# A change to a kernel

A Trainium2 kernel in raw Bass. Each change is traced through the code before it is run; then its result is given, and at the end why.

## The inputs

From the reference program:

~~~python
kernel_name = 'mk_flamingo_gated_d1_seqx_r2_9e9e82'
~~~

The reference program's inputs, by name, type and shape:

~~~text
x: float32 [32, 256, 512]
ctx_1024: float32 [32, 256, 512]
g_xattn: float32 [1]
g_ffn: float32 [1]
L0_xattn_w_q: float32 [512, 512]
L0_xattn_b_q: float32 [512]
L0_xattn_w_k: float32 [512, 512]
L0_xattn_b_k: float32 [512]
L0_xattn_w_v: float32 [512, 512]
L0_xattn_b_v: float32 [512]
L0_xattn_w_o: float32 [512, 512]
L0_xattn_b_o: float32 [512]
L0_ffn_weight: float32 [512, 512]
L0_ffn_bias: float32 [512]
~~~

## The kernel

This version passes the check below. Parts that the changes do not touch are left out, as marked.

~~~python
from contextlib import ExitStack
import concourse.bass as bass
from concourse import mybir
F32 = mybir.dt.float32
F32R = mybir.dt.float32r
BF16 = mybir.dt.bfloat16
F8 = mybir.dt.float8e4
ALU = mybir.AluOpType
ACT = mybir.ActivationFunctionType
AX = mybir.AxisListType
P = 128
HEADS = 16
# ... lines 13 to 18 left out
TIE = 2.0 ** -20
SLOTS = HEADS
# ... lines 21 to 33 stand in the diff
ADD_SLOT = 14
WSCALE_SLOT = 8
ROUND_SLOT = 11
# ... lines 37 to 44 stand in the diff
    T = S // P
    KC = D // P
    DK = D // HEADS
    NB = D // FP6_BLOCK
    SCALE = -float(DK) ** -0.5
    STEPS = B + STAGES - 1
# ... lines 51 to 62 stand in the diff
        return not isinstance(n, int) or n > 0
    with ExitStack() as es:
        def sb(name, shape, dt=F32):
            return es.enter_context(nc.sbuf_tensor(name, shape, dt))
        def pb(name):
            return es.enter_context(nc.psum_tensor(name, [P, 512], F32))
        def sem(name):
            return es.enter_context(nc.semaphore(name))
# ... lines 71 to 76 left out
        gate = sb("gate", [P, 2])
        bias_q = sb("bias_q", [P, KC])
        bias_k = sb("bias_k", [P, KC])
# ... lines 80 to 86 stand in the diff
        aT_lo = sb("aT_lo", [P, KC, S], F32R)
        cT_hi = sb("cT_hi", [P, KC, S], F32R)
        cT_lo = sb("cT_lo", [P, KC, S], F32R)
        q_hi = sb("q_hi", [P, 2, S], F32R)
        q_lo = sb("q_lo", [P, 2, S], F32R)
        k_hi = sb("k_hi", [P, 2, S], F32R)
        k_lo = sb("k_lo", [P, 2, S], F32R)
# ... lines 94 to 100 stand in the diff
        den = sb("den", [P, 2, T, HEADS])
# ... lines 102 to 109 stand in the diff
        var1 = sb("var1", [P, T])
        rstd1 = sb("rstd1", [P, T])
        stats2 = sb("stats2", [P, T, 6])
        mom2 = sb("mom2", [P, T, 2])
        var2 = sb("var2", [P, T])
        rstd2 = sb("rstd2", [P, T])
        amax = sb("amax", [P, T * NB])
        blk = sb("blk", [P, T * NB])
        blk_inv = sb("blk_inv", [P, T * NB])
        blk_up = sb("blk_up", [P, T * NB])
        free = all_probs[:, :, :].rearrange("p h k -> p (h k)")
# ... lines 121 to 140 stand in the diff
        whi_ok = sem("whi_ok")
        wlo_ok = sem("wlo_ok")
# ... lines 143 to 147 left out
        bv_lo_ok = sem("bv_lo_ok")
        addo_done = sem("addo_done")
# ... lines 150 to 156 stand in the diff
        va1 = sem("va1")
        rs1 = sem("rs1")
        xn_ok = sem("xn_ok")
        xb_ok = sem("xb_ok")
        st2, mo2, va2, rs2 = sem("st2"), sem("mo2"), sem("va2"), sem("rs2")
        done = {k: sem(f"{k}_done") for k in ("xT", "cT", "dT", "q", "k", "v", "o", "f")}
        hi_ok = {k: sem(f"{k}_hi_ok") for k in ("xT", "cT", "dT", "q", "k", "oT")}
        left = {k: sem(f"{k}_left") for k in ("xT", "cT", "dT", "q", "k", "v", "o", "f")}
        s_done = sem("s_done")
        max_ok = sem("max_ok")
# ... lines 167 to 170 left out
        pT_even = sem("pT_even")
        pT_odd = sem("pT_odd")
        av_done = sem("av_done")
        olo_ok = sem("olo_ok")
# ... lines 175 to 181 left out
        xf_ok = sem("xf_ok")
        def batch_of(t, b):
            return t[bass.ds(b, 1), :, :].rearrange("o (t p) d -> p (o t) d", p=P)
# ... lines 185 to 189 left out
            return b.rearrange("(c p) -> p c", p=P)
        def across(b):
# ... lines 192 to 198 stand in the diff
                    if at(i, WEIGHT_SLOTS[w][0]) and slot == its_slot:
                        yield KC * n + c, w, c
        def place(ph, lag):
            return (ph - lag) % X_RING
        def side(ph, lag):
            return (ph - lag) % 2
# ... lines 205 to 224 stand in the diff
            def load_weight(w):
                for n, arrived in enumerate(raw_in[w]):
                    cols = slice(n * D // 2, (n + 1) * D // 2)
                    sp.dma_start(raw[w][:, :, cols],
                                 w_dram[w][:, cols].rearrange("(c p) d -> p c d", p=P)).then_inc(arrived, 16)
            def load_first():
                load_weight("k")
                load_weight("q")
                for t, src in ((gates[:, 0:1], g_xattn), (gates[:, 1:2], g_ffn)):
                    sp.dma_start(t, across(src)).then_inc(small_in, 16)
# ... lines 235 to 243 stand in the diff
                sp.wait_ge(wT_done, KC * (WEIGHTS.index("q") + 1))
                load_weight("o")
            def stack(kind, b, pair):
                dst, sources = (q_stack, (q_hi, q_lo, q_hi)) if kind == "q" else (k_stack, (k_hi, k_hi, k_lo))
                for j in range(GROUP):
                    for r, src in enumerate(sources):
                        h = 2 * GROUP * pair + j
                        sp.dma_start(dst[r * DK:(r + 1) * DK, h:h + GROUP + 1:GROUP, :].bitcast(F32),
                                     src[j * DK:(j + 1) * DK, :, :].bitcast(F32)).then_inc(
# ... lines 253 to 263 stand in the diff
                    sp.dma_start(cs[:, :, :], batch_of(ctx_in, i)).then_inc(c_in, 16)
                if at(i, 0):
                    load_first()
                if at(i, 1):
                    load_last()
                if live(i - 2):
# ... lines 270 to 278 stand in the diff
                        sp.wait_ge(max_ok, HEADS * (b - 1) + HEADS // 2)
                    else:
                        sp.wait_ge(left["k"], 2 * b + 1)
                    stack("k", b, 0)
# ... lines 283 to 290 stand in the diff
            nc.gpsimd.memset(causal[:, :], 0.0).then_inc(consts, 1)
            nc.gpsimd.memset(minus_half[:, :], -0.5).then_inc(consts, 1)
# ... lines 293 to 297 left out
            def divide(b, h, sd):
                pool.wait_ge(rden_ok, HEADS * b + h + 1)
                for t, cols in enumerate((slice(0, P), slice(P, 3 * P))):
                    p = probs[:, h % P_RING, cols]
# ... lines 302 to 325 stand in the diff
                    nc.gpsimd.tensor_tensor(blocks(wf_rows), blocks(wf_rows), wide(wblk_inv, FP6_BLOCK),
                                            ALU.mult).then_inc(wz_ok, 1)
                    pool.wait_ge(w8_ok, 1)
                    nc.gpsimd.tensor_tensor(blocks(wf_rows), blocks(w8_rows), wide(wblk_up, FP6_BLOCK),
                                            ALU.mult).then_inc(wd_ok, 1)
                for s in range(SLOTS):
                    lag, h = (2, s - 1) if s else (3, SLOTS - 1)
                    if live(i - lag):
                        divide(i - lag, h, side(ph, lag))
                    b = i - 1
                    if at(i, 1) and s == XB_SLOTS[0]:
                        pool.wait_ge(add_ok, 2)
                    if s in XB_SLOTS and live(b):
                        pool.wait_ge(xn_ok, 2 * b + 2)
                        xb = xs[:, place(ph, 1), XB_SLOTS.index(s), :]
                        nc.gpsimd.tensor_tensor(xb, xb, add_o[:, :], ALU.add).then_inc(xb_ok, 1)
                    if s == LN1_SLOT + 1 and live(i):
# ... lines 343 to 351 stand in the diff
            pe.wait_ge(ident_ok, 1)
            def three(out, a_hi, a_lo, b_hi, b_lo, chunks=range(KC)):
                for c in chunks:
                    nc.tensor.matmul(out, a_hi(c), b_hi(c), start=c == 0, stop=False)
# ... lines 356 to 361 stand in the diff
                elif w != "f" and c % 2 == 0:
                    pe.wait_ge(raw_in[w][c // 2], 16)
                if u >= len(weight_ps):
                    pe.wait_ge(wlo_ok, u - len(weight_ps) + 1)
                for m in range(KC):
                    last = nc.tensor.transpose(weight_ps[u % len(weight_ps)][:, m * P:(m + 1) * P],
                                               raw[w][:, m, c * P:(c + 1) * P], ident[:, :])
                last.then_inc(wT_done, 1)
# ... lines 370 to 376 stand in the diff
                bank = s_ps[h % 2]
                if h % 8 in (0, 2):
                    pe.wait_ge(stacked["q"][h // 8][h % 8 // 2], STACK_DMAS * 16 * (b + 1))
                    pe.wait_ge(stacked["k"][h // 8][h % 8 // 2], STACK_DMAS * 16 * (b + 1))
                if some(n - 1):
                    pe.wait_ge(max_ok, n - 1)
# ... lines 383 to 385 left out
            def transpose_probs(b, h):
                pe.wait_ge(div_ok, HEADS * b + h + 1)
                if some(n := 8 * b + h // 2):
                    pe.wait_ge(pT_odd if h % 2 else pT_even, n)
                for m in range(3):
# ... lines 391 to 415 stand in the diff
                if kind in ("xT", "cT", "dT"):
                    src = {"xT": xn, "cT": cs, "dT": yz}[kind]
                    if kind == "xT":
                        pe.wait_ge(xn_ok, 2 * b + half + 1)
# ... lines 420 to 423 left out
                    for c in range(KC):
                        last = nc.tensor.transpose(bank[:, c * P:(c + 1) * P], src[:, half, c * P:(c + 1) * P],
                                                   ident[:, :])
                elif kind in ("q", "k"):
# ... lines 428 to 432 left out
                    last = three(bank[:, m * S:(m + 1) * S],
# ... lines 434 to 436 left out
                else:
                    hi, lo, src = {"v": (cT_hi, cT_lo, "cT"), "o": (oT_hi, oT_lo, None),
                                   "f": (aT_hi, aT_lo, "dT")}[kind]
                    if part == 0 and kind == "o":
                        pe.wait_ge(olo_ok, 2 * b + 2)
                    elif part == 0:
                        pe.wait_ge(left[src], 2 * b + half + 1)
                    last = three(bank[:, :], lambda c: hi[:, c, tok], lambda c: lo[:, c, tok],
# ... lines 445 to 455 stand in the diff
                    pe.wait_ge(add_ok, 1)
# ... lines 457 to 470 stand in the diff
                        bias_through_o()
            for_steps(step)
        @block.scalar
        def _(act):
            def weight_hi(u, w, c):
                act.wait_ge(wT_done, u + 1)
                nc.scalar.activation(w_hi[w][:, c, :], weight_ps[u % len(weight_ps)][:, :], ACT.Copy,
                                     scale=weight_scale[w]).then_inc(whi_ok, 1)
            def gates_and_biases():
                act.wait_ge(small_in, 16 * 5)
                nc.scalar.activation(gate[:, :], gates[:, :], ACT.Tanh).then_inc(gate_ok, 1)
                nc.scalar.activation(bias_q[:, :], bias_q[:, :], ACT.Copy, scale=SCALE).then_inc(gate_ok, 1)
                nc.scalar.activation(oT_hi[:, :, 0:P], wide(bias_v[:, :], P), ACT.Copy).then_inc(bv_hi_ok, 1)
                act.wait_ge(gate_ok, 2)
            def exponentials(b, h, sd):
                n = HEADS * b + h
                act.wait_ge(max_ok, n + 1)
                for t, cols in enumerate((slice(0, P), slice(P, 3 * P))):
                    last = nc.scalar.activation(probs[:, h % P_RING, cols], probs[:, h % P_RING, cols], ACT.Exp,
# ... lines 490 to 504 stand in the diff
                            act.wait_ge(stacked[kind][1 - half][e], STACK_DMAS * 16 * n)
                    dst, bias = (q_hi, bias_q) if kind == "q" else (k_hi, bias_k)
                    for m in range(2):
                        last = nc.scalar.activation(dst[:, m, :], bank[:, m * S:(m + 1) * S], ACT.Identity,
                                                    bias=bias[:, 2 * half + m:2 * half + m + 1])
                    last.then_inc(hi_ok[kind], 1)
                else:
                    dst = cT_hi if kind == "cT" else aT_hi
                    if kind == "cT":
                        if some(n := 2 * b):
                            act.wait_ge(done["k"], n)
                            act.wait_ge(done["v"], n)
                    elif kind == "xT":
                        if some(n := 2 * (b - 3) + half + 1):
                            act.wait_ge(done["f"], n)
                    else:
                        act.wait_ge(done["q"], 2 * (min(b + 2, B - 1) if isinstance(b, int) else b + 2) + 2)
                    nc.scalar.activation(dst[:, :, half * P:(half + 1) * P],
                                         bank[:, :].rearrange("p (c k) -> p c k", c=KC),
                                         ACT.Copy).then_inc(hi_ok[kind], 1)
            def to_grid(b, t):
                act.wait_ge(gate_ok, 2)
                act.wait_ge(z_ok[t], b + 1)
                nc.scalar.activation(y8[:, t, :], yz[:, t, :], ACT.Copy, scale=GRID, bias=-TIE * GRID,
                                     saturate=False).then_inc(y8_ok[t], 1)
            def output_hi(b, r):
# ... lines 531 to 555 stand in the diff
                    if at(i, 1) and s == BIAS_SLOT:
                        gates_and_biases()
                    if at(i, 1) and s == ROUND_SLOT:
# ... lines 559 to 567 stand in the diff
            def weight_lo(u, w, c):
                dve.wait_ge(whi_ok, u + 1)
                nc.vector.scalar_tensor_tensor(w_lo[w][:, c, :], weight_ps[u % len(weight_ps)][:, :], weight_scale[w],
# ... lines 571 to 577 stand in the diff
                dve.wait_ge(wscale_ok, 1)
                nc.vector.tensor_scalar(wblk, wmax, 1.0 / FP6_MAX, SCALE_MIN, ALU.mult,
# ... lines 580 to 582 left out
                nc.vector.tensor_scalar(wblk_up, wblk, 1.0 / GRID, None, ALU.mult).then_inc(wscale_ok, 1)
# ... lines 584 to 590 stand in the diff
                dve.wait_ge(bv_hi_ok, 1)
                nc.vector.tensor_tensor(oT_lo[:, :, 0:P], wide(bias_v[:, :], P), oT_hi[:, :, 0:P].bitcast(F32),
                                        ALU.subtract).then_inc(bv_lo_ok, 1)
                dve.wait_ge(gate_ok, 2)
            def maxima(b, h, sd):
# ... lines 596 to 601 left out
                for t, cols in enumerate((slice(0, P), slice(P, 3 * P))):
                    last = nc.vector.tensor_tensor_reduce(
# ... lines 604 to 606 left out
            def moments(n, tiles, src, stats, mom, var, st, mo, va):
                for t in tiles:
                    last = nc.vector.bn_stats(stats[:, t, :], src[:, t, :])
                last.then_inc(st, 1)
                dve.wait_ge(ident_ok, 2)
                dve.wait_ge(st, n)
                for t in tiles:
                    last = nc.vector.bn_aggr(mom[:, t, :], stats[:, t, :])
                last.then_inc(mo, 1)
# ... lines 616 to 623 stand in the diff
                    for m in range(2):
                        last = nc.vector.scalar_tensor_tensor(
                            lo[:, m, :], bank[:, m * S:(m + 1) * S], bias[:, 2 * half + m:2 * half + m + 1],
                            hi[:, m, :].bitcast(F32), ALU.add, ALU.subtract)
                    last.then_inc(left[kind], 1)
# ... lines 629 to 644 stand in the diff
                    tok = slice(half * P, (half + 1) * P)
                    nc.vector.tensor_tensor(lo[:, :, tok], bank[:, :].rearrange("p (c k) -> p c k", c=KC),
                                            hi[:, :, tok].bitcast(F32), ALU.subtract).then_inc(left[kind], 1)
            def reciprocals(b, h, sd):
                dve.wait_ge(p_ok, HEADS * b + h + 1)
# ... lines 650 to 669 stand in the diff
                                        ALU.max).then_inc(blk_ok, 1)
                dve.wait_ge(blk_ok, 2 * b + t + 1)
# ... lines 672 to 677 stand in the diff
                        maxima(i - 2, s, side(ph, 2))
# ... lines 679 to 701 stand in the diff
                        bias_v_lo()
                    if at(i, 1) and s == WSCALE_SLOT:
                        weight_scales()
                    if at(i, 1) and s == ADD_SLOT + 1:
                        added()
# ... lines 707 to 719 stand in the diff
def kernel(**inputs):
# ... lines 721 to 726 left out
    for name in _INS:
        a = _np.ascontiguousarray(inputs[name])
        arrays[f"in_{name}"] = a
        args.append(nc.dram_tensor(f"in_{name}", a.shape, _mybir.dt.from_np(a.dtype), kind="ExternalInput").ap())
# ... lines 731 to 734 left out
~~~

## The check

Each version is built for the chip and then run in the instruction-level simulator with its race detector on. The run must end, and the outputs must be finite and agree with the reference within bounds. A version can fail by a data race, a semaphore race, a deadlock, NaN or inf, wrong values, a read of memory that it has not written, or a refusal by the build. The simulator fills memory that was never written with NaN and refuses most reads of bytes that still belong to an earlier tile.

## Change 1, to the kernel above

~~~diff
--- before.py
+++ after.py
@@ -21,13 +21,14 @@
 GROUP = 4
 PT_LAG = 3
 AV_HEADS = 2 * GROUP
-AV_LAG = 11
-OUT_SLOTS = ((AV_LAG + 1) % SLOTS, (AV_LAG + AV_HEADS + 1) % SLOTS)
+AV_SLOT = 3
+AV_STEPS = 3
 UNITS = [("cT", 0, 1), ("cT", 1, 1), ("q", 1, 2), ("dT", 0, 4), ("k", 0, 1), ("dT", 1, 4), ("f", 0, 4), ("xT", 0, 1),
          ("f", 1, 4), ("xT", 1, 1), ("o", 0, 3), ("o", 1, 3), ("q", 0, 1), ("v", 0, 1), ("k", 1, 1), ("v", 1, 1)]
-BANKS = (0, 1, 2, 0, 1, 2, 0, 1, 2, 0, 1, 2, 0, 1, 0, 2)
+LAST_O = ((1, ("dT", 0)), (4, ("dT", 1)), (4, ("o", 0)), (5, ("o", 1)), (9, ("f", 0)), (10, ("f", 1)))
+BANKS = 4
 PARTS = {"cT": 1, "xT": 1, "dT": 1, "q": 4, "k": 4, "v": 4, "o": 4, "f": 4}
-SLOT_PARTS = (2, 4, 4, 1, 1, 5, 4, 2, 3, 4, 4, 1, 3, 3, 3, 2)
+SLOT_PARTS = (2, 4, 4, 0, 2, 5, 4, 2, 3, 4, 3, 3, 3, 3, 2, 2)
 WEIGHT_SLOTS = {"k": (1, (0, 0, 0, 0)), "q": (1, (0, 0, 0, 0)), "v": (1, (6, 9, 9, 9)), "o": (1, (10, 12, 12, 13)),
                 "f": (1, (13, 14, 14, 14))}
 BIAS_SLOT = 1
@@ -37,8 +38,8 @@
 STAGES = 5
 XB_SLOTS = (9, 12)
 LN1_SLOT = 6
-XN_SLOT = SLOTS - 1
-X_RING = 4
+XN_SLOTS = (2, 3)
+X_RING = 5
 P_RING = 4
 def fused_kernel(nc, x, ctx_in, g_xattn, g_ffn, w_q, b_q, w_k, b_k, w_v, b_v, w_o, b_o, w_f, b_f, out):
     B, S, D = x.shape
@@ -51,12 +52,32 @@
     WEIGHTS = "kqvof"
     w_dram = dict(zip(WEIGHTS, (w_k, w_q, w_v, w_o, w_f)))
     STACK_DMAS = 3 * GROUP // 2
-    assert T == 2 and GROUP * DK == P and KC * GROUP == HEADS and len(UNITS) == len(BANKS)
-    parts = [(u, part) for u, (kind, _, _) in enumerate(UNITS) for part in range(PARTS[kind])]
-    slot_of = [s for s in range(SLOTS) for _ in range(SLOT_PARTS[s])]
-    assert len(parts) == len(slot_of)
+    assert T == 2 and GROUP * DK == P and KC * GROUP == HEADS
     def live(b):
         return not isinstance(b, int) or 0 <= b < B
+    usual = [(u, part) for u, (kind, _, _) in enumerate(UNITS) for part in range(PARTS[kind])]
+    slot_of = [s for s in range(SLOTS) for _ in range(SLOT_PARTS[s])]
+    assert len(usual) == len(slot_of)
+    lag_of = {(kind, half): lag for kind, half, lag in UNITS}
+    work = {}
+    for i in range(STEPS):
+        if i == B + 2:
+            for s, (kind, half) in LAST_O:
+                work.setdefault((i, s), []).extend((kind, half, i - lag_of[kind, half], p) for p in range(PARTS[kind]))
+        else:
+            for (u, part), s in zip(usual, slot_of):
+                kind, half, lag = UNITS[u]
+                if live(i - lag):
+                    work.setdefault((i, s), []).append((kind, half, i - lag, part))
+    taken = []
+    for i in range(STEPS):
+        for s in range(SLOTS):
+            if s == AV_SLOT and live(i - AV_STEPS):
+                taken += [("av", r, i - AV_STEPS) for r in range(2)]
+            taken += [(kind, half, b) for kind, half, b, part in work.get((i, s), ()) if part == 0]
+            if (i, s) == (1, ADD_SLOT):
+                taken.append(("bias", 0, 0))
+    place_of = {who: n for n, who in enumerate(taken)}
     def at(i, n):
         return isinstance(i, int) and i == n
     def some(n):
@@ -80,7 +101,8 @@
         bias_v = sb("bias_v", [P, KC])
         add_o = sb("add_o", [P, D])
         add_f = sb("add_f", [P, D])
-        xs = sb("xs", [P, X_RING, T, D])
+        xs_yz = sb("xs_yz", [P, X_RING + 1, T, D])
+        xs, yz = xs_yz[:, :X_RING], xs_yz[:, X_RING]
         cs = sb("cs", [P, T, D])
         xn = sb("xn", [P, T, D])
         aT_hi = sb("aT_hi", [P, KC, S], F32R)
@@ -94,7 +116,7 @@
         q_stack = sb("q_stack", [3 * DK, HEADS, S], F32R)
         k_stack = sb("k_stack", [3 * DK, HEADS, S], F32R)
         vs = sb("vs", [P, 2, T, D])
-        all_probs = sb("all_probs", [P, P_RING + AV_HEADS, 3 * P])
+        all_probs = sb("all_probs", [P, P_RING + HEADS, 3 * P])
         probs = all_probs[:, :P_RING, :]
         probsT = all_probs[:, P_RING:, :]
         neg_max = sb("neg_max", [P, 2, T, HEADS])
@@ -102,8 +124,6 @@
         rden = sb("rden", [P, 2, T, HEADS])
         oT_hi = sb("oT_hi", [P, KC, S], F32R)
         oT_lo = sb("oT_lo", [P, KC, S], F32R)
-        x1 = sb("x1", [P, 2, T, D])
-        yz = sb("yz", [P, T, D])
         y8 = sb("y8", [P, T, D], F8)
         stats1 = sb("stats1", [P, T, 6])
         mom1 = sb("mom1", [P, T, 2])
@@ -121,20 +141,19 @@
         x_places = xs[:, 2:4].rearrange("p r t d -> p (r t) d")
         raw = {"k": vs[:, :, :, :].rearrange("p n t d -> p (n t) d"), "q": x_places,
                "v": free[:, :KC * D].rearrange("p (c d) -> p c d", c=KC),
-               "o": x_places, "f": x1[:, :, :, :].rearrange("p n t d -> p (n t) d")}
+               "o": x_places, "f": xs_yz[:, X_RING - 1:].rearrange("p r t d -> p (r t) d")}
         wf_rows = raw["f"].rearrange("p c d -> p (c d)")
         w8_rows = free[:, KC * D:KC * D + KC * D // 4].bitcast(F8)
         wmax, wblk, wblk_inv, wblk_up = (free[:, KC * D + KC * D // 4 + n * KC * NB:][:, :KC * NB] for n in range(4))
         weight_scale = {"q": SCALE, "k": 1.0, "v": 1.0, "o": gate[:, 0:1], "f": gate[:, 1:2]}
-        proj = [pb(f"proj{n}") for n in range(max(BANKS) + 1)]
+        proj = [pb(f"proj{n}") for n in range(BANKS)]
         s_ps = [pb(f"s_ps{n}") for n in range(2)]
         pT_ps = [pb(f"pT_ps{n}") for n in range(2)]
-        oT_ps = pb("oT_ps")
         weight_ps = s_ps + pT_ps
         consts = sem("consts")
         ident_ok = sem("ident_ok")
         small_in = sem("small_in")
-        raw_in = {w: [sem(f"raw_{w}_in{n}") for n in range(2)] for w in WEIGHTS if w != "f"}
+        raw_in = {w: [sem(f"raw_{w}_in{n}") for n in range(2)] for w in WEIGHTS}
         added_in = sem("added_in")
         gate_ok = sem("gate_ok")
         wT_done = sem("wT_done")
@@ -150,7 +169,7 @@
         add_ok = sem("add_ok")
         x_in = sem("x_in")
         c_in = sem("c_in")
-        x1_moved = [sem(f"x1_moved{n}") for n in range(2)]
+        out_moved = sem("out_moved")
         stacked = {k: [[sem(f"{k}_stacked{n}_{e}") for e in range(2)] for n in range(2)] for k in "qk"}
         st1 = sem("st1")
         mo1 = sem("mo1")
@@ -192,7 +211,7 @@
             return b.partition_broadcast(P)
         def for_steps(step):
             for i in range(STEPS):
-                step(i, i % X_RING)
+                step(i, i)
         def weight_chunks(i, slot):
             for n, w in enumerate(WEIGHTS):
                 for c, its_slot in enumerate(WEIGHT_SLOTS[w][1]):
@@ -205,20 +224,16 @@
         def transposed_head(i, s):
             lag = 2 if s >= PT_LAG else 3
             return lag, i - lag, (s - PT_LAG) % SLOTS
-        def finished(slot, ago=1):
-            for (u, part), at_slot in zip(parts, slot_of):
-                kind, half, lag = UNITS[u]
-                if at_slot == (slot - ago) % SLOTS and part == PARTS[kind] - 1:
-                    yield u, kind, half, lag + (slot < ago)
-        def bank_before(u, i):
-            bank = BANKS[u]
-            while True:
-                u, i = (u - 1, i) if u else (len(UNITS) - 1, i - 1)
-                if isinstance(i, int) and i < 0:
-                    return None
-                kind, half, lag = UNITS[u]
-                if BANKS[u] == bank and live(i - lag):
-                    return kind, 2 * (i - lag) + half + 1
+        def finished(i, s, ago=1):
+            n = SLOTS * i + s - ago
+            for kind, half, b, part in work.get((n // SLOTS, n % SLOTS), ()):
+                if part == PARTS[kind] - 1:
+                    yield kind, half, b
+        def bank_of(kind, half, b):
+            return proj[place_of[kind, half, b] % BANKS]
+        def bank_before(kind, half, b):
+            n = place_of[kind, half, b] - BANKS
+            return taken[n] if n >= 0 else None
         block = es.enter_context(nc.Block())
         @block.sync
         def _(sp):
@@ -235,9 +250,9 @@
                 for t, src in ((bias_q, b_q), (bias_k, b_k), (bias_v, b_v)):
                     sp.dma_start(t[:, :], column(src), allow_slow_non_contiguous=True).then_inc(small_in, 16)
             def load_last():
-                for n, arrived in enumerate(x1_moved):
-                    sp.dma_start(x1[:, n, :, :], w_f[n * S:(n + 1) * S, :].rearrange("(c p) d -> p c d", p=P)).then_inc(
-                        arrived, 16)
+                for n, arrived in enumerate(raw_in["f"]):
+                    sp.dma_start(raw["f"][:, 2 * n:2 * n + 2, :],
+                                 w_f[n * S:(n + 1) * S, :].rearrange("(c p) d -> p c d", p=P)).then_inc(arrived, 16)
                 load_weight("v")
                 for t, src in ((add_o, b_o), (add_f, b_f)):
                     sp.dma_start(t[:, :], across(src)).then_inc(added_in, 16)
@@ -253,11 +268,17 @@
                                          stacked[kind][pair][j // 2], 16)
             def step(i, ph):
                 if live(i - 2):
+                    if some(n := HEADS * (i - 2)):
+                        sp.wait_ge(max_ok, n)
                     sp.wait_ge(left["k"], 2 * (i - 2) + 2)
                     stack("k", i - 2, 1)
                 if live(i):
-                    if some(n := 2 * i):
-                        sp.wait_ge(xn_ok, n)
+                    if i == 1:
+                        sp.wait_ge(xn_ok, 2)
+                    elif 1 < i < X_RING:
+                        sp.wait_ge(wT_done, KC * len(WEIGHTS))
+                    elif i >= X_RING:
+                        sp.wait_ge(out_moved, 16 * T * (i - X_RING + 1))
                     sp.dma_start(xs[:, place(ph, 0), :, :], batch_of(x, i)).then_inc(x_in, 16)
                     if some(n := 2 * i):
                         sp.wait_ge(done["cT"], n)
@@ -270,9 +291,10 @@
                     sp.wait_ge(left["q"], 2 * (i - 2) + 2)
                     stack("q", i - 2, 1)
                 if live(i - 4):
-                    sp.wait_ge(left["f"], 2 * (i - 4) + 2)
-                    sp.dma_start(batch_of(out, i - 4), x1[:, side(ph, 4), :, :]).then_inc(
-                        x1_moved[side(ph, 4)], 16)
+                    for half in range(T):
+                        sp.wait_ge(left["f"], 2 * (i - 4) + half + 1)
+                        sp.dma_start(out[i - 4, half * P:(half + 1) * P, :], xs[:, place(ph, 4), half, :]).then_inc(
+                            out_moved, 16)
                 b = i - 1
                 if live(b):
                     if some(b):
@@ -283,8 +305,7 @@
                     sp.wait_ge(left["q"], 2 * b + 1)
                     stack("q", b, 0)
             for_steps(step)
-            for n in range(2):
-                sp.wait_ge(x1_moved[n], 16 + 16 * (B // 2))
+            sp.wait_ge(out_moved, 16 * T * B)
         @block.gpsimd
         def _(pool):
             nc.gpsimd.memset(ident[:, :], 0.0).then_inc(consts, 1)
@@ -302,24 +323,25 @@
                     last = nc.gpsimd.tensor_tensor(p, p, rden[:, sd, t, h:h + 1].to_broadcast([P, (1 + t) * P]),
                                                    ALU.mult)
                 last.then_inc(div_ok, 1)
-            def deviation(b, t, _):
+            def deviation(b, t):
                 pool.wait_ge(va2, 2 * b + t + 1)
                 nc.gpsimd.tensor_tensor(rstd2[:, t:t + 1], var2[:, t:t + 1], minus_half[:, t:t + 1],
                                         ALU.pow).then_inc(rs2, 1)
-            def scaled(b, t, _):
+            def scaled(b, t):
                 pool.wait_ge(inv_ok, 2 * b + t + 1)
                 nc.gpsimd.tensor_tensor(blocks(yz[:, t, :]), blocks(yz[:, t, :]),
                                         wide(blk_inv[:, t * NB:(t + 1) * NB], FP6_BLOCK),
                                         ALU.mult).then_inc(z_ok[t], 1)
-            def dequantised(b, t, _):
+            def dequantised(b, t):
                 pool.wait_ge(ident_ok, 2)
                 pool.wait_ge(y8_ok[t], b + 1)
                 nc.gpsimd.tensor_tensor(blocks(yz[:, t, :]), blocks(y8[:, t, :]),
                                         wide(blk_up[:, t * NB:(t + 1) * NB], FP6_BLOCK),
                                         ALU.mult).then_inc(xd_ok, 1)
-            def with_bias(b, t, sd):
+            def with_bias(b, t):
                 pool.wait_ge(y_ok, 2 * b + t + 1)
-                nc.gpsimd.tensor_tensor(x1[:, sd, t, :], x1[:, sd, t, :], add_f[:, :], ALU.add).then_inc(xf_ok, 1)
+                x1 = xs[:, b % X_RING, t, :]
+                nc.gpsimd.tensor_tensor(x1, x1, add_f[:, :], ALU.add).then_inc(xf_ok, 1)
             def step(i, ph):
                 if at(i, 1):
                     pool.wait_ge(wscale_ok, 4)
@@ -343,9 +365,9 @@
                         pool.wait_ge(va1, i + 1)
                         nc.gpsimd.tensor_tensor(rstd1[:, :], var1[:, :], minus_half[:, :], ALU.pow).then_inc(rs1, 1)
                     for ago, stage in ((1, deviation), (4, scaled), (7, dequantised), (9, with_bias)):
-                        for _, kind, half, lag in finished(s, ago):
-                            if kind == "o" and live(i - lag):
-                                stage(i - lag, half, side(ph, lag))
+                        for kind, half, of in finished(i, s, ago):
+                            if kind == "o":
+                                stage(of, half)
             for_steps(step)
         @block.tensor
         def _(pe):
@@ -356,6 +378,14 @@
                     nc.tensor.matmul(out, a_hi(c), b_lo(c), start=False, stop=False)
                     last = nc.tensor.matmul(out, a_lo(c), b_hi(c), start=False, stop=c == KC - 1)
                 return last
+            def free_bank(kind, half, b):
+                before = bank_before(kind, half, b)
+                if before and before[0] == "av":
+                    pe.wait_ge(olo_ok, 2 * before[2] + before[1] + 1)
+                elif before and before[0] == "bias":
+                    pe.wait_ge(add_ok, 1)
+                elif before:
+                    pe.wait_ge(left[before[0]], 2 * before[2] + before[1] + 1)
             def transpose_weight(u, w, c):
                 if w == "f" and c == 0:
                     pe.wait_ge(wd_ok, 1)
@@ -370,7 +400,8 @@
             def bias_through_o():
                 pe.wait_ge(bv_lo_ok, 1)
                 pe.wait_ge(wlo_ok, KC * (WEIGHTS.index("o") + 1))
-                three(oT_ps[:, :], lambda c: oT_hi[:, c, 0:P], lambda c: oT_lo[:, c, 0:P],
+                free_bank("bias", 0, 0)
+                three(bank_of("bias", 0, 0)[:, :], lambda c: oT_hi[:, c, 0:P], lambda c: oT_lo[:, c, 0:P],
                       lambda c: w_hi["o"][:, c, :], lambda c: w_lo["o"][:, c, :]).then_inc(addo_done, 1)
             def scores(b, h):
                 n = HEADS * b + h
@@ -391,25 +422,27 @@
                     last = nc.tensor.transpose(pT_ps[h % 2][:, m * P:(m + 1) * P],
                                                probs[:, h % P_RING, m * P:(m + 1) * P], ident[:, :])
                 last.then_inc(pT_done, 1)
-            def weigh_values(b, r, sd):
-                pe.wait_ge(pT_even, 8 * b + 4 * r + 4)
-                pe.wait_ge(pT_odd, 8 * b + 4 * r + 4)
+            def weigh_values(b, sd):
+                pe.wait_ge(pT_even, 8 * b + 8)
+                pe.wait_ge(pT_odd, 8 * b + 8)
                 pe.wait_ge(left["v"], 2 * b + 2)
-                if some(n := 2 * b + r):
-                    pe.wait_ge(olo_ok, n)
-                for half in range(2):
-                    for kt in range(T):
-                        for j in range(GROUP):
-                            d = (AV_HEADS * r + GROUP * half + j) * DK
-                            last = nc.tensor.matmul(
-                                oT_ps[j * DK:(j + 1) * DK, half * S + kt * P:(half + 1) * S], vs[:, sd, kt, d:d + DK],
-                                probsT[:, GROUP * half + j, 2 * P * kt:2 * P + P * kt], start=kt == 0,
-                                stop=kt == T - 1, tile_position=(0, j * DK))
-                last.then_inc(av_done, 1)
-            def unit(u, part, kind, half, b, i):
-                bank = proj[BANKS[u]]
-                if part == 0 and (before := bank_before(u, i)):
-                    pe.wait_ge(left[before[0]], before[1])
+                for r in range(2):
+                    free_bank("av", r, b)
+                    bank = bank_of("av", r, b)
+                    for half in range(2):
+                        for kt in range(T):
+                            for j in range(GROUP):
+                                h = AV_HEADS * r + GROUP * half + j
+                                last = nc.tensor.matmul(
+                                    bank[j * DK:(j + 1) * DK, half * S + kt * P:(half + 1) * S],
+                                    vs[:, sd, kt, h * DK:(h + 1) * DK],
+                                    probsT[:, h, 2 * P * kt:2 * P + P * kt], start=kt == 0,
+                                    stop=kt == T - 1, tile_position=(0, j * DK))
+                    last.then_inc(av_done, 1)
+            def unit(kind, half, b, part):
+                bank = bank_of(kind, half, b)
+                if part == 0:
+                    free_bank(kind, half, b)
                 if part == 0 and at(b, 0) and kind in WEIGHTS:
                     pe.wait_ge(wlo_ok, KC * (WEIGHTS.index(kind) + 1))
                 tok = slice(half * P, (half + 1) * P)
@@ -445,11 +478,6 @@
                                  lambda c: w_hi[kind][:, c, :], lambda c: w_lo[kind][:, c, :], (part,))
                 if part == PARTS[kind] - 1:
                     last.then_inc(done[kind], 1)
-            def units(i, s):
-                for (u, part), its_slot in zip(parts, slot_of):
-                    kind, half, lag = UNITS[u]
-                    if its_slot == s and live(i - lag):
-                        unit(u, part, kind, half, i - lag, i)
             def step(i, ph):
                 if at(i, 2):
                     pe.wait_ge(wlo_ok, len(WEIGHTS) * KC)
@@ -457,14 +485,13 @@
                 for s in range(SLOTS):
                     if live(i - 2):
                         scores(i - 2, s)
-                    if s % AV_HEADS == AV_LAG % AV_HEADS:
-                        lag = 2 if s >= AV_LAG else 3
-                        if live(i - lag):
-                            weigh_values(i - lag, (s - AV_LAG) // AV_HEADS % 2, side(ph, lag))
+                    if s == AV_SLOT and live(i - AV_STEPS):
+                        weigh_values(i - AV_STEPS, side(ph, AV_STEPS))
                     lag, b, h = transposed_head(i, s)
                     if live(b):
                         transpose_probs(b, h)
-                    units(i, s)
+                    for kind, half, of, part in work.get((i, s), ()):
+                        unit(kind, half, of, part)
                     for chunk in weight_chunks(i, s):
                         transpose_weight(*chunk)
                     if at(i, 1) and s == ADD_SLOT:
@@ -490,15 +517,15 @@
                                                 scale=-1.0, bias=neg_max[:, sd, t, h:h + 1],
                                                 accum_out=den[:, sd, t, h:h + 1])
                 last.then_inc(p_ok, 1)
-            def unit(u, kind, half, b, sd):
-                bank = proj[BANKS[u]]
+            def unit(kind, half, b):
+                bank = bank_of(kind, half, b)
                 if kind in ("o", "f"):
                     return
                 act.wait_ge(done[kind], 2 * b + half + 1)
                 if kind == "v":
                     if some(n := 2 * (b - 1)):
                         act.wait_ge(av_done, n)
-                    nc.scalar.activation(vs[:, sd, half, :], bank[:, :], ACT.Copy).then_inc(left["v"], 1)
+                    nc.scalar.activation(vs[:, side(b, 0), half, :], bank[:, :], ACT.Copy).then_inc(left["v"], 1)
                 elif kind in ("q", "k"):
                     if some(n := b + half):
                         for e in range(2):
@@ -531,25 +558,24 @@
                 act.wait_ge(av_done, 2 * b + r + 1)
                 if some(n := 2 * b):
                     act.wait_ge(done["o"], n)
-                nc.scalar.activation(oT_hi[:, 2 * r:2 * r + 2, :].rearrange("p m s -> p (m s)"), oT_ps[:, :],
+                nc.scalar.activation(oT_hi[:, 2 * r:2 * r + 2, :].rearrange("p m s -> p (m s)"),
+                                     bank_of("av", r, b)[:, :],
                                      ACT.Copy).then_inc(hi_ok["oT"], 1)
             def step(i, ph):
                 for s in range(SLOTS):
-                    for u, kind, half, lag in finished(s):
-                        if live(i - lag):
-                            unit(u, kind, half, i - lag, side(ph, lag))
-                    if s == OUT_SLOTS[1] and live(i - 3):
-                        output_hi(i - 3, 1)
-                    if s == OUT_SLOTS[0] and live(i - 2):
-                        output_hi(i - 2, 0)
+                    for kind, half, of in finished(i, s):
+                        unit(kind, half, of)
+                    if s == AV_SLOT + 1 and live(i - AV_STEPS):
+                        for r in range(2):
+                            output_hi(i - AV_STEPS, r)
                     if live(i - 2):
                         exponentials(i - 2, s, side(ph, 2))
                     lag, b, h = transposed_head(i, s)
                     if live(b) and h % 2:
                         act.wait_ge(pT_done, HEADS * b + h + 1)
-                        if some(n := 2 * b + h // AV_HEADS):
-                            act.wait_ge(av_done, n)
-                        nc.scalar.activation(probsT[:, h % AV_HEADS, :], pT_ps[1][:, 0:3 * P],
+                        if some(b):
+                            act.wait_ge(av_done, 2 * (b - 1) + h // AV_HEADS + 1)
+                        nc.scalar.activation(probsT[:, h, :], pT_ps[1][:, 0:3 * P],
                                              ACT.Copy).then_inc(pT_odd, 1)
                     for chunk in weight_chunks(i, s - 1):
                         weight_hi(*chunk)
@@ -559,9 +585,9 @@
                         act.wait_ge(wz_ok, 1)
                         nc.scalar.activation(w8_rows, wf_rows, ACT.Copy, scale=GRID, bias=-TIE * GRID,
                                              saturate=False).then_inc(w8_ok, 1)
-                    for _, kind, half, lag in finished(s, 6):
-                        if kind == "o" and live(i - lag):
-                            to_grid(i - lag, half)
+                    for kind, half, of in finished(i, s, 6):
+                        if kind == "o":
+                            to_grid(of, half)
             for_steps(step)
         @block.vector
         def _(dve):
@@ -571,7 +597,7 @@
                                                w_hi[w][:, c, :].bitcast(F32), ALU.mult,
                                                ALU.subtract).then_inc(wlo_ok, 1)
             def weight_scales():
-                for arrived in x1_moved:
+                for arrived in raw_in["f"]:
                     dve.wait_ge(arrived, 16)
                 nc.vector.tensor_reduce(wmax, blocks(wf_rows), AX.X, ALU.max,
                                         apply_absolute_value=True).then_inc(wscale_ok, 1)
@@ -584,7 +610,7 @@
             def added():
                 dve.wait_ge(added_in, 16 * 2)
                 dve.wait_ge(addo_done, 1)
-                nc.vector.scalar_tensor_tensor(add_o[:, :], add_o[:, :], gate[:, 0:1], oT_ps[:, :], ALU.mult,
+                nc.vector.scalar_tensor_tensor(add_o[:, :], add_o[:, :], gate[:, 0:1], bank_of("bias", 0, 0)[:, :], ALU.mult,
                                                ALU.add).then_inc(add_ok, 1)
                 nc.vector.tensor_scalar(add_f[:, :], add_f[:, :], gate[:, 1:2], None, ALU.mult).then_inc(add_ok, 1)
             def bias_v_lo():
@@ -616,8 +642,9 @@
                 dve.wait_ge(mo, n)
                 nc.vector.tensor_scalar(var[:, tiles[0]:tiles[-1] + 1], mom[:, tiles[0]:tiles[-1] + 1, 1], LN_EPS, None,
                                         ALU.add).then_inc(va, 1)
-            def unit(u, kind, half, b, pl, sd):
-                bank = proj[BANKS[u]]
+            def unit(kind, half, b):
+                bank = bank_of(kind, half, b)
+                x1 = xs[:, b % X_RING]
                 if kind in ("q", "k"):
                     dve.wait_ge(hi_ok[kind], 2 * b + half + 1)
                     hi, lo, bias = (q_hi, q_lo, bias_q) if kind == "q" else (k_hi, k_lo, bias_k)
@@ -629,16 +656,13 @@
                 elif kind == "o":
                     dve.wait_ge(done["o"], 2 * b + half + 1)
                     dve.wait_ge(xb_ok, 2 * b + half + 1)
-                    dve.wait_ge(x1_moved[sd], 16 + 8 * b - 8 * sd)
-                    nc.vector.tensor_tensor(x1[:, sd, half, :], bank[:, :], xs[:, pl, half, :],
-                                            ALU.add).then_inc(left["o"], 1)
+                    nc.vector.tensor_tensor(x1[:, half, :], bank[:, :], x1[:, half, :], ALU.add).then_inc(left["o"], 1)
                     dve.wait_ge(left["o"], 2 * b + half + 1)
-                    moments(2 * b + half + 1, (half,), x1[:, sd], stats2, mom2, var2, st2, mo2, va2)
+                    moments(2 * b + half + 1, (half,), x1, stats2, mom2, var2, st2, mo2, va2)
                 elif kind == "f":
                     dve.wait_ge(done["f"], 2 * b + half + 1)
                     dve.wait_ge(xf_ok, 2 * b + half + 1)
-                    nc.vector.tensor_tensor(x1[:, sd, half, :], bank[:, :], x1[:, sd, half, :],
-                                            ALU.add).then_inc(left["f"], 1)
+                    nc.vector.tensor_tensor(x1[:, half, :], bank[:, :], x1[:, half, :], ALU.add).then_inc(left["f"], 1)
                 elif kind != "v":
                     dve.wait_ge(hi_ok[kind], 2 * b + half + 1)
                     hi, lo = (cT_hi, cT_lo) if kind == "cT" else (aT_hi, aT_lo)
@@ -650,20 +674,21 @@
                 nc.vector.reciprocal(rden[:, sd, :, h], den[:, sd, :, h]).then_inc(rden_ok, 1)
             def output_lo(b, r):
                 dve.wait_ge(hi_ok["oT"], 2 * b + r + 1)
-                nc.vector.tensor_tensor(oT_lo[:, 2 * r:2 * r + 2, :].rearrange("p m s -> p (m s)"), oT_ps[:, :],
+                nc.vector.tensor_tensor(oT_lo[:, 2 * r:2 * r + 2, :].rearrange("p m s -> p (m s)"),
+                                        bank_of("av", r, b)[:, :],
                                         oT_hi[:, 2 * r:2 * r + 2, :].rearrange("p m s -> p (m s)").bitcast(F32),
                                         ALU.subtract).then_inc(olo_ok, 1)
-            def normalise(b, t, sd):
+            def normalise(b, t):
                 dve.wait_ge(rs2, 2 * b + t + 1)
                 if some(b):
                     dve.wait_ge(done["dT"], 2 * b + t - 1)
-                nc.vector.tensor_scalar(yz[:, t, :], x1[:, sd, t, :], mom2[:, t, 0:1], rstd2[:, t:t + 1],
+                nc.vector.tensor_scalar(yz[:, t, :], xs[:, b % X_RING, t, :], mom2[:, t, 0:1], rstd2[:, t:t + 1],
                                         ALU.subtract, ALU.mult).then_inc(y_ok, 1)
-            def block_maxima(b, t, _):
+            def block_maxima(b, t):
                 dve.wait_ge(y_ok, 2 * b + t + 1)
                 nc.vector.tensor_reduce(amax[:, t * NB:(t + 1) * NB], blocks(yz[:, t, :]), AX.X,
                                         ALU.max, apply_absolute_value=True).then_inc(amax_ok, 1)
-            def scales(b, t, _):
+            def scales(b, t):
                 own = slice(t * NB, (t + 1) * NB)
                 dve.wait_ge(amax_ok, 2 * b + t + 1)
                 nc.vector.tensor_scalar(blk[:, own], amax[:, own], 1.0 / FP6_MAX, SCALE_MIN, ALU.mult,
@@ -672,6 +697,12 @@
                 nc.vector.reciprocal(blk_inv[:, own], blk[:, own])
                 nc.vector.tensor_scalar(blk_up[:, own], blk[:, own], 1.0 / GRID, None,
                                         ALU.mult).then_inc(inv_ok, 1)
+            def normal_rows(b, t):
+                dve.wait_ge(rs1, b + 1)
+                if some(n := 2 * b):
+                    dve.wait_ge(done["xT"], n)
+                nc.vector.tensor_scalar(xn[:, t, :], xs[:, b % X_RING, t, :], mom1[:, t, 0:1], rstd1[:, t:t + 1],
+                                        ALU.subtract, ALU.mult).then_inc(xn_ok, 1)
             def step(i, ph):
                 for s in range(SLOTS):
                     if live(i - 2):
@@ -679,23 +710,23 @@
                     lag, h = (2, s - 1) if s else (3, SLOTS - 1)
                     if live(i - lag):
                         reciprocals(i - lag, h, side(ph, lag))
+                    if s in XN_SLOTS and i > 1 and live(i - 1):
+                        normal_rows(i - 1, XN_SLOTS.index(s))
                     lag, b, h = transposed_head(i, s)
                     if live(b) and h % 2 == 0:
                         dve.wait_ge(pT_done, HEADS * b + h + 1)
-                        if some(n := 2 * b + h // AV_HEADS):
-                            dve.wait_ge(av_done, n)
-                        nc.vector.tensor_copy(probsT[:, h % AV_HEADS, :], pT_ps[0][:, 0:3 * P]).then_inc(pT_even, 1)
+                        if some(b):
+                            dve.wait_ge(av_done, 2 * (b - 1) + h // AV_HEADS + 1)
+                        nc.vector.tensor_copy(probsT[:, h, :], pT_ps[0][:, 0:3 * P]).then_inc(pT_even, 1)
                     for ago, stage in ((4, scales), (3, block_maxima), (2, normalise)):
-                        for _, kind, half, lag in finished(s, ago):
-                            if kind == "o" and live(i - lag):
-                                stage(i - lag, half, side(ph, lag))
-                    for u, kind, half, lag in finished(s):
-                        if live(i - lag):
-                            unit(u, kind, half, i - lag, place(ph, lag), side(ph, lag))
-                    if s == OUT_SLOTS[1] and live(i - 3):
-                        output_lo(i - 3, 1)
-                    if s == OUT_SLOTS[0] and live(i - 2):
-                        output_lo(i - 2, 0)
+                        for kind, half, of in finished(i, s, ago):
+                            if kind == "o":
+                                stage(of, half)
+                    for kind, half, of in finished(i, s):
+                        unit(kind, half, of)
+                    if s == AV_SLOT + 1 and live(i - AV_STEPS):
+                        for r in range(2):
+                            output_lo(i - AV_STEPS, r)
                     for chunk in weight_chunks(i, s - 1):
                         weight_lo(*chunk)
                     if at(i, 1) and s == ADD_SLOT - 1:
@@ -707,13 +738,9 @@
                     if s == LN1_SLOT and live(i):
                         dve.wait_ge(x_in, 16 * (i + 1))
                         moments(i + 1, (0, 1), xs[:, place(ph, 0)], stats1, mom1, var1, st1, mo1, va1)
-                    if s == XN_SLOT and live(i):
-                        dve.wait_ge(rs1, i + 1)
-                        if some(n := 2 * i):
-                            dve.wait_ge(done["xT"], n)
+                    if i == 0 and s == SLOTS - 1:
                         for t in range(T):
-                            nc.vector.tensor_scalar(xn[:, t, :], xs[:, place(ph, 0), t, :], mom1[:, t, 0:1],
-                                                    rstd1[:, t:t + 1], ALU.subtract, ALU.mult).then_inc(xn_ok, 1)
+                            normal_rows(0, t)
             for_steps(step)
 _INS = ["x", "ctx_1024", "g_xattn", "g_ffn", "L0_xattn_w_q", "L0_xattn_b_q", "L0_xattn_w_k", "L0_xattn_b_k",
         "L0_xattn_w_v", "L0_xattn_b_v", "L0_xattn_w_o", "L0_xattn_b_o", "L0_ffn_weight", "L0_ffn_bias"]
~~~

### Trace

1. Hunks, in the diff's order.
- Constants: the `av` work moves to `AV_SLOT = 3`, lag 3, both halves together. `LAST_O`, four `BANKS`, new `SLOT_PARTS`, `XN_SLOTS`, `X_RING` 5.
- Tables `work`, `taken`, `place_of`.
- `xs_yz` replaces `xs`, `yz`, `x1`; `all_probs` gains 8 heads; `raw["f"]` moves.
- PSUM: `proj` has 4 banks and `oT_ps` goes. Semaphores: `raw_in["f"]` and `out_moved` replace `x1_moved`.
- `step(i, i)`; `finished` and `bank_before` are rewritten, and `bank_of` is added.
- SP: new waits on `max_ok`, `wT_done` and `out_moved`, and output per half.
- Pool, PE, ACT and DVE: `x1` becomes the `xs` place, `probsT` is indexed by `h`, `free_bank` is added, and `normal_rows` runs one step later.

2. Part counts. `SLOT_PARTS` sums to 23 + 23 = 46. `UNITS` gives 6 single-part units (6) and 10 four-part units (40), also 46. By slot: s0 cT0 cT1; s1 q1; s2 dT0 and k0 parts 0-2; s3 nothing but av; s4 k0 part 3 and dT1; s5 f0 xT0; s6 f1; s7-8 xT1 o0; s9 o1; s10-11 q0; s11-12 v0; s12-13 k1; s14-15 v1. The assertion holds.

3. Space. PSUM is 4 + 2 + 2 = 8 banks, the whole of it. In SBUF, `xs` 16384, `x1` 8192 and `yz` 4096 become 24576, which saves 4096 bytes; `all_probs` adds 8·384·4 = 12288. Net growth is 8192.
With D=512, S=256 and KC=4: ten weight planes (if separate, declarations omitted) 81920; `xs_yz` 24576; `cs`, `xn` 8192; `aT`, `cT` 16384; q/k planes 8192; stacks 32768; `vs` 8192; `all_probs` 30720; `oT` 8192; add vectors 4096; `y8` 1024; about 2.5 KB of small tensors including two 512-byte masks. The total is near 226800.
The same sum for the passing kernel is about 218600, already above 208 KiB = 212992, so the bound here must be higher, at most 224 KiB = 229376. At most about 2.5 KB remain. Some declarations are omitted, so a small risk stays.

4. Does the bank order match PE's issue order? PE does `scores`, `weigh_values`, transposes, `work`, weight chunks, then the bias; `taken` lists av, work, bias in that order. Step 1 gives cT0 cT1 k0 xT0 xT1 q0 v0 k1 v1 bias = places 0 to 9. The bias takes bank 1 and waits for place 5: `left["q"]` ≥ 1. In a middle step, 18 places: av0 follows cT1, av1 follows q1, dT1 follows dT0, f0 follows k0. av is issued in the middle of k0, but k0's bank returns only at f0, after k0 part 3. Each wait is on the last reader: `olo_ok`, `add_ok` or `left`. A k0 group interrupted by av is in another bank, and `first_mm` clears only its own bank, as the Trainium skill's PSUM page states. No conflict.

5. Can those waits form a cycle? PE at s3 needs `left` of cT1 (DVE s1) and q1 (DVE s2), and `pT_odd` for head 15 (transposed at s2). f0 at s5 needs k0 from DVE s5; the DVE work before it needs scores and a transpose that PE issues earlier in s5. ACT's k0 there needs `stacked["k"][1]` of the preceding batch, issued at the start of this SP step. Closed.

6. `probsT`. Heads 0-12 of batch b are copied in step b+2 and 13-15 at s0-s2 of step b+3; av reads at s3, before PE transposes head 0 of b+1. The copy waits `2 * (b - 1) + h // AV_HEADS + 1`: for batch 1, `av_done` ≥ 1 for heads 0-7 and ≥ 2 for 8-15. Every overwrite follows its reader. `free` overlays only the first 2816 floats, last used for weights in step 1.

7. The x ring. `xs` places 2 and 3 hold raw q then o; place 4 and `yz` hold raw f. For i=2,3,4 SP waits `wT_done` ≥ 20, so all raw readers are finished. For i=5, `out_moved` ≥ 32 is both halves of batch 0, all that was issued by then; i=6 needs 64, likewise exact. The final wait is 32·B. `yz` is first written by `normalise` in step 3, after DVE's `weight_lo` chain saw the f transposes.

8. Does `x_in` become ambiguous, with x[i+1] in flight before x[i] landed? The Trainium skill's DMA page warns that two DMAs on one semaphore can fill each other's count. x[1] waits `xn_ok` ≥ 2, so x[0] landed. x[2] waits `wT_done` 20, which follows `wd_ok`, which follows `wscale_ok` from DVE slot 8 of step 1, after DVE's wait on `x_in` ≥ 32 at slot 6. x[3] follows the new `max_ok` ≥ 16, raised at slot 15 of step 2, after the `x_in` ≥ 48 wait. Later steps repeat that.

9. Stack overwrites formerly leaned on the `xn_ok` wait. The pair-1 stacks of batch i-2 now wait `max_ok` ≥ 16(i-2), all heads of batch i-3. For pair 0 with b > 0 the only k wait printed is `max_ok` ≥ 16(b-1)+8, raised at s7. Does it still cover k0, now finished at s4? DVE handles k0 at s5, ahead of the s7 maxima on its FIFO queue. Closed.

10. Layer norm. `normal_rows(i-1)` reads `mom1` and `rstd1` at s2 and s3; `moments` rewrites at s6, and Pool rewrites `rstd1` only after that `va1`. It waits `done["xT"]` ≥ 2b before overwriting `xn`; xT0 is issued at s5. Pool's in-place `xb` at s9 waits `xn_ok` ≥ 2b+2, so the raw x has been read. The o add, `with_bias` after `y_ok`, and the f add after `xf_ok` follow on the same place.

11. Step B+2. `LAST_O` emits dT and f for B-2 and o for B-1, exactly the live lags. o0 at s4 waits `olo_ok` 2b+2 from DVE s4. `normalise(B-1, 0)` at s6 waits `done["dT"]` ≥ 2(B-2)+1, given at s1. The bank predecessors are dT0 for o0, av0 for o1, av1 for f0 and dT1 for f1, all released earlier. `with_bias` for B-2 runs at s1 and s2, before f0 at s9.
In step B+3, does dT of B-1 overwrite `aT_hi` under f of B-2? ACT waits `done["dT"]`, and PE matmuls complete in program order (the Trainium skill's tensor-engine page), so f has finished.

12. `vs`: v(b) writes side b%2 after `av_done` ≥ 2(b-1); its old reader, av(b-2), ran at s3 of the same step. `oT_hi` waits `done["o"]` ≥ 2b. Operand legality: the in-place DVE add has one PSUM input, and Pool touches only SBUF.

13. Weighing: no fault appears. The riskiest new access is the x load into a place that also held raw weights or an unsent output; `sp.wait_ge(out_moved, 16 * T * (i - X_RING + 1))` and the `wT_done` wait close it. The remaining doubt is the tight SBUF total. The forecast is that the version passes.

Verdict before the run: it passes the check (chance of passing: 83 in 100).

### Result

The version passed the check. It also gave the right result on a Trainium2 chip.

## Why change 1 passed

A near version failed with a data race:

~~~text
RaceCondition: Single-core race (core 0)
WRITE(k_stack) without proper synchronization with prior op READ(k_stack) which is PE instruction #401, but this WRITE is only synchronized with PE instructions through #391. The current op is SDMA packets on HWDGE queue of SP (qSPDynamicHW) engines 0,1,2,3,4,5,6,7,8,9,10,11,12,13,14,15 (#104 on engine 0).
Prior Instruction I-4827 :  PE Matmult wait:S[max_ok]>=14 out=[dt.float32@s_ps1_set+128:[[512, 128], [1, 256]]] in=[dt.float32r@k_stack_set+3840:[[4096, 96], [1, 256]], dt.float32r@q_stack_set+3968:[[4096, 96], [1, 128]]] start_tensor_calc=True stop_tensor_calc=True tile_size=(128, 128) tile_position=(0, 0) 
[cut]
~~~

From that version to this one:

~~~diff
--- before.py
+++ after.py
@@ -212,5 +212,5 @@
         def for_steps(step):
             for i in range(STEPS):
-                step(i, i % X_RING)
+                step(i, i)
         def weight_chunks(i, slot):
             for n, w in enumerate(WEIGHTS):
@@ -269,4 +269,6 @@
             def step(i, ph):
                 if live(i - 2):
+                    if some(n := HEADS * (i - 2)):
+                        sp.wait_ge(max_ok, n)
                     sp.wait_ge(left["k"], 2 * (i - 2) + 2)
                     stack("k", i - 2, 1)
~~~

The tightest place is the reuse of `k_stack`. At SP step i, `stack("k", i - 2, 1)` overwrites heads 8-15, which the scores of batch i-3 read during step i-1.

In the passing kernel `left["k"]` covered this. The old `SLOT_PARTS` ended k1 in slot 14, so DVE ran its unit in slot 15, after `maxima` of head 15. The new table ends k1 in slot 13; DVE raises `left["k"]` in slot 14, before head 15's maxima. The added `sp.wait_ge(max_ok, n)`, n = 16(i-2), restores the order.

The near version lacks that wait. Its message names the PE read: `S[max_ok]>=14` is the `n - 1` of n = 15, and `k_stack_set+3840` is 15·256, so head 15 of batch 0, written into `s_ps1`. The write is likely batch 1's pair-1 stack at step 3.

The rule is in the code and the message: a DMA overwriting heads of the stack must wait on something that follows the last score matmul that reads those heads.

The other hunk matters separately. With `X_RING` 5, `i % X_RING` loses parity for `side`: at i = 5, `side(ph, 3)` gives 1 while batch 2's values sit on side 0. That effect alone was not run.

The trace in hindsight. The forecast was right. Step 9 decided it: it found the `max_ok` wait that covers all heads of batch i-3.

Step 9 is false in "Stack overwrites formerly leaned on the `xn_ok` wait". That wait stood after the pair-1 `k` stack in its step, and the preceding step's reached only rows normalised in step i-2. The old cover was `left["k"]`, raised in DVE slot 15; it is now raised in slot 14.

Step 13 ranked the x load riskiest; the near failure was in `k_stack`.

Step 3's total rested on omitted declarations, and the build settles that space doubt. Step 6's "first 2816 floats" rested on the unprinted `FP6_BLOCK`. The counts in steps 2, 4, 7, 8 and 11 recompute.

To carry over. When a change moves work between slots, recheck every wait whose semaphore covered another reader only through an engine's program order. Compare the slot of the new increment with the slot of the last read that it used to follow.
